# A change to a kernel

A Trainium2 kernel in raw Bass. Each change is traced through the code before it is run; then its result is given, and at the end why.

## The inputs

From the reference program:

~~~python
kernel_name = 'mk_adj_resnorm_d2_adj_r2_4a912c'
~~~

The reference program's inputs, by name, type and shape:

~~~text
x: float32 [5120, 64]
adj: float32 [5120, 5120]
L0_gnn_W_u: float32 [64, 64]
L0_gnn_diag_u: float32 [2048]
L0_gnn_par_u: float32 [2]
L0_gnn_W_i: float32 [64, 64]
L0_gnn_diag_i: float32 [3072]
L0_gnn_par_i: float32 [2]
L0_gnn_ln_gamma: float32 [64]
L0_gnn_ln_beta: float32 [64]
L1_gnn_t: float32 [1]
L1_gnn_B: float32 [64, 64]
L1_gnn_W1: float32 [65, 128]
L1_gnn_b1: float32 [128]
L1_gnn_W2: float32 [128, 64]
L1_gnn_b2: float32 [64]
~~~

## The kernel

This version passes the check below. Parts that the changes do not touch are left out, as marked.

~~~python
from contextlib import ExitStack
import concourse.bass as bass
from concourse import mybir
F32 = mybir.dt.float32
F32R = mybir.dt.float32r
ALU = mybir.AluOpType
ACT = mybir.ActivationFunctionType
AX = mybir.AxisListType
P = 128
D = 64
N = 5120
T = N // P
H = 128
USERS = 2048
LN_EPS = 1e-5
W = 256
NB = N // W
CH = W // P
G = 4
NG = T // G
RAW = NG
HN = G * P // 2
X_PARTS = [G, 3 * G, 6 * G, T]
ROUNDS = NG + 4
BLK = 32
Q = P // BLK
ROWS2 = 256
RB = ROWS2 // BLK
NG2 = N // ROWS2
PIECES = 2
QW = N // PIECES // Q
SETS = N // P
SETS_P = SETS // PIECES
SLOTS = 4
TJ = 10
TPP = SETS_P // TJ
TBUF = 3
ZB = 8
G2 = ROWS2 // P
OC = D + 1
BANK_YT, BANK_Y = 0, 1
BANK_T = 2
BANK_P2 = 6
BANK_XST, BANK_E = 6, 7
BANK_H = 2
BANK_X1T, BANK_HID, BANK_Z, BANK_U = 4, 5, 0, 1
BANK_ZM = 2
BANK_ACC = 6
BANK_OUT = 1
def build(nc, x, adj, W_u, diag_u, par_u, W_i, diag_i, par_i, ln_gamma, ln_beta, t, B, W1, b1, W2, b2, out):
    ctx = ExitStack()
    with ctx:
        def sb(name, shape, dt=F32, scope=ctx):
            return scope.enter_context(nc.sbuf_tensor(name, shape, dt))
        def sem(name):
            return ctx.enter_context(nc.semaphore(name))
        ps = ctx.enter_context(nc.psum_tensor("ps", [P, 8, 512], F32))
        ident = sb("ident", [P, P])
        X = sb("X", [P, T, D])
        hT = sb("hT", [P, N])
# ... lines 61 to 77 left out
        minus_half = sb("minus_half", [P, G])
        add_halves = sb("add_halves", [P, D])
        centre = sb("centre", [P, 2, D])
        BTc = sb("BTc", [D, D])
        w2c = sb("w2c", [H, D])
        b2c = sb("b2c", [P, D])
        csum = sb("csum", [P, 3])
        out_sel = sb("out_sel", [P, OC])
        yT = sb("yT", [P, W])
        y = sb("y", [P, CH, D])
        hid = sb("hid", [P, G * P])
        accT = sb("accT", [P, 2, ROWS2])
        with ExitStack() as first:
            raw = sb("raw", [P, RAW, G, W], scope=first)
            AT = sb("AT", [P, NG, CH, G * P], scope=first)
            E = sb("E", [P, T, D], scope=first)
        xs = hT[:, 0:2 * G * D].rearrange("p (s t d) -> p s t d", s=2, d=D)
        xsT = hT[0:D, 2 * G * D:2 * G * D + G * P]
        SCRATCH = 2 * G * D + G * P
        with ExitStack() as second:
            raw2 = sb("raw2", [P, SLOTS, RB, QW], scope=second)
            tt = sb("tt", [P, TBUF, TJ, ROWS2], scope=second)
            Z = sb("Z", [P, T, D], scope=second)
            Zm = sb("Zm", [P, SETS, D], scope=second)
            xS = sb("xS", [D, SETS, Q, BLK], scope=second)
            a = sb("a", [P, 2, G, D], scope=second)
            sq = sb("sq", [P, 2, G, D + 1], scope=second)
            sums = sb("sums", [P, G], scope=second)
            sqsum = sb("sqsum", [P, 2, G], scope=second)
            rstd = sb("rstd", [P, 2, G], scope=second)
            x1 = sb("x1", [P, 2, G, D], scope=second)
            ot = sb("ot", [P, G2, OC], scope=second)
            oz = sb("oz", [P, G2, D], scope=second)
            o = sb("o", [P, G2, D], scope=second)
            osq = sb("osq", [P, G2, D], scope=second)
            ovar = sb("ovar", [P, 3, G2], scope=second)
            eps_t = sb("eps_t", [P, G2], scope=second)
        R = X
        xT = hT[0:D, :]
        e_consts_in, consts_in = sem("e_consts_in"), sem("consts_in")
        x_in = [sem(f"x_in{i}") for i in range(len(X_PARTS))]
        diag_turned, diag_made, B_turned, BT_made = sem("diag_turned"), sem("diag_made"), sem("B_turned"), sem("BT_made")
        raw_in = [sem(f"raw_in{s}") for s in range(RAW)]
        id_zero, id_made = sem("id_zero"), sem("id_made")
        pp_made, hb_made = sem("pp_made"), sem("hb_made")
        xs_made, xs_turned, xsT_copied, e_mm, e_made = (sem(n) for n in ("xs_made", "xs_turned", "xsT_copied", "e_mm", "e_made"))
        x_doubled, base_made = sem("x_doubled"), sem("base_made")
        hT_zeroed, scratch_zeroed = sem("hT_zeroed"), sem("scratch_zeroed")
        t_done, at_ready = sem("t_done"), sem("at_ready")
        p1_done, yT_copied, y_turned = sem("p1_done"), sem("yT_copied"), sem("y_turned")
        y_ready = sem("y_ready")
        p2_done, h_added = sem("p2_done"), sem("h_added")
        add_made, centre_made, eps_set = sem("add_made"), sem("centre_made"), sem("eps_set")
        h_centred, sq1_made, sq1_summed, rstd1_ready, h_scaled = (
            sem(n) for n in ("h_centred", "sq1_made", "sq1_summed", "rstd1_ready", "h_scaled"))
        sq2_made, sq2_summed, rstd2_ready = sem("sq2_made"), sem("sq2_summed"), sem("rstd2_ready")
# ... lines 134 to 140 left out
        zm_mm, zm_copied = sem("zm_mm"), sem("zm_copied")
        raw2_sp = [sem(f"raw2_sp{c}") for c in range(SLOTS)]
        raw2_act = [sem(f"raw2_act{c}") for c in range(SLOTS)]
        tt_made, tt_read = sem("tt_made"), sem("tt_read")
        acc_copied, o_turned, ot_made = sem("acc_copied"), sem("o_turned"), sem("ot_made")
        oz_made, o_part, o_made, o_squared = sem("oz_made"), sem("o_part"), sem("o_made"), sem("o_squared")
        ovar_made, orstd_made, out_made = sem("ovar_made"), sem("orstd_made"), sem("out_made")
        stored = sem("stored")
        adj_cols = adj.rearrange("(g r p) c -> p g r c", r=G, p=P)
        out_v = out.rearrange("(t p) d -> p t d", p=P)
        x_v = x.rearrange("(t p) d -> p t d", p=P)
        UT = USERS // P
        E_CONSTS, CONSTS = 7, 8
        RSTD_SCALE = float(D) ** 0.5
        def quarter(n, q):
            m, c = n // PIECES, n % PIECES
            rows = adj[m * ROWS2:(m + 1) * ROWS2, (c * Q + q) * QW:(c * Q + q + 1) * QW]
            return rows.rearrange("(b r) c -> r b c", r=BLK)
        def load_quarter(eng, n, q, landed):
            eng.dma_start(raw2[q * BLK:(q + 1) * BLK, n % SLOTS, :, :], quarter(n, q)).then_inc(landed, 16)
        def wait_slot(eng, n):
            if n >= SLOTS:
                eng.wait_ge(tt_made, TPP * (n - SLOTS + 1))
            else:
                free = p1_done if n < SLOTS // 2 else p2_done
                eng.wait_ge(free, 2 * (NG * (NB - 1) + (n % 2 + 1) * NG // 2))
        def set_runs(g):
            runs, b = [], 0
            while b < G * Q:
                c, rest = divmod(g * G * Q + b, Q * SETS_P)
                q, j = divmod(rest, SETS_P)
                end = min(G * Q, b + SETS_P - j)
                runs.append((b, end, c * SETS_P + j, q))
                b = end
            return runs
        RUNS = [len(set_runs(g)) for g in range(NG)]
        def acc(m):
            return ps[:, BANK_ACC + m % 2, 0:ROWS2]
        block = ctx.enter_context(nc.Block())
        @block.sync
        def _(sp):
            def load_x(i):
                tiles = slice(X_PARTS[i - 1] if i else 0, X_PARTS[i])
                sp.dma_start(X[:, tiles, :], x_v[:, tiles, :]).then_inc(x_in[i], 16)
            def load_consts():
                with nc.allow_non_contiguous_dma("small constants, once"):
                    for dst, src in (
                        (gam[:, :], ln_gamma.partition_broadcast(P)),
                        (b2r[:, :], b2.partition_broadcast(P)),
                        (Bs[:, :], B),
                        (w1[:, :], W1[0:D, :]),
                        (w1t[:, :], W1[D:D + 1, :].rearrange("a h -> h a")),
                        (b1c[:, :], b1.rearrange("(h a) -> h a", a=1)),
                        (tc[:, :], t.partition_broadcast(P)),
                        (w2[:, :], W2),
                    ):
                        sp.dma_start(dst, src).then_inc(consts_in, 16)
            def load_block(J, peeled):
                first_col = J * W if peeled else sp.snap(J * W)
                for g in range(NG):
                    if peeled and 1 <= g < len(X_PARTS):
                        load_x(g)
                    if peeled and g == NG // 2:
                        load_consts()
                    s = g % RAW
                    if not peeled:
                        sp.wait_ge(p1_done, 2 * (NG * (J - 1) + g + 1))
                    sp.dma_start(raw[:, s, :, :], adj_cols[:, g, :, bass.ds(first_col, W)]).then_inc(raw_in[s], 16)
            load_x(0)
            with nc.allow_non_contiguous_dma("small constants, once"):
                sp.dma_start(wu[:, :], W_u).then_inc(e_consts_in, 16)
                sp.dma_start(wi[:, :], W_i).then_inc(e_consts_in, 16)
                sp.dma_start(pars[:, 0:2], par_u.partition_broadcast(P)).then_inc(e_consts_in, 16)
            load_block(0, True)
            with sp.Fori(1, NB) as J:
                load_block(J, False)
            def store(m):
                sp.wait_ge(out_made, m + 1)
                sp.dma_start(out_v[:, m * G2:(m + 1) * G2, :], R[:, m * G2:(m + 1) * G2, :]).then_inc(stored, 16)
            for n in range(PIECES * NG2):
                wait_slot(sp, n)
                for q in (0, 1):
                    load_quarter(sp, n, q, raw2_sp[n % SLOTS])
                if n % PIECES == PIECES - 1 and n // PIECES >= 4:
                    store(n // PIECES - 4)
            for m in range(NG2 - 4, NG2):
                store(m)
            sp.wait_ge(stored, 16 * NG2)
        @block.scalar
        def _(act):
            with nc.allow_non_contiguous_dma("small constants, once"):
# ... lines 232 to 236 left out
                ):
                    act.dma_start(dst, src).then_inc(e_consts_in, 16)
            def copy_xsT(g):
                act.wait_ge(xs_turned, g + 1)
                if g:
                    act.wait_ge(e_mm, g)
                act.copy(xsT, ps[0:D, BANK_XST, :]).then_inc(xsT_copied, 1)
            def copy_yT(J):
                act.wait_ge(p1_done, 2 * NG * J)
                act.copy(yT[:, :], ps[:, BANK_YT, 0:W]).then_inc(yT_copied, 1)
            def keep_tiles(J, peeled):
                for g in range(NG):
                    if peeled and g + 2 < NG:
                        copy_xsT(g + 2)
                    n = NG * J + g
                    act.wait_ge(t_done, n + 1)
                    if not peeled:
                        act.wait_ge(p2_done, 2 * (NG * (J - 1) + g + 1))
                    b0 = BANK_T + g % 2 * CH
                    act.copy(AT[:, g, :, :], ps[:, b0:b0 + CH, :]).then_inc(at_ready, 1)
            copy_xsT(0)
            copy_xsT(1)
            keep_tiles(0, True)
            with act.Fori(1, NB) as J:
                copy_yT(J)
                keep_tiles(J, False)
            copy_yT(NB)
            for i in range(ROUNDS):
                if 3 <= i < NG + 3:
                    g = i - 3
                    act.wait_ge(x1_turned, g + 1)
                    act.copy(xT[:, g * G * P:(g + 1) * G * P], ps[0:D, BANK_X1T, :]).then_inc(xT_copied, 1)
                    for b0, b1, set0, q in set_runs(g):
                        act.copy(xS[:, set0:set0 + b1 - b0, q, :],
                                 ps[0:D, BANK_X1T, b0 * BLK:b1 * BLK].rearrange("k (j c) -> k j c", c=BLK)).then_inc(xS_copied, 1)
                if i < NG:
                    act.wait_ge(h_centred, i + 1)
                    if i == 0:
                        act.wait_ge(eps_set, 2)
                    else:
                        act.wait_ge(sq1_summed, i)
                    hv = ps[:, BANK_H + i % 2, :].rearrange("p (t w d) -> p t w d", w=2, d=D)
# ... lines 279 to 285 left out
                if 3 <= i < NG + 3:
# ... lines 287 to 289 left out
                    act.wait_ge(z_mm, g + 1)
                    act.copy(Z[:, tiles, :], zv).then_inc(z_copied, 1)
                    act.wait_ge(hid_mm, g + 1)
                    if g == 0:
# ... lines 294 to 297 left out
            def load_piece(n):
                wait_slot(act, n)
                for q in (2, 3):
                    load_quarter(act, n, q, raw2_act[n % SLOTS])
# ... lines 302 to 307 left out
            def finish(m):
                act.wait_ge(tt_read, 2 * PIECES * TPP * (m + 1))
                if m >= 2:
                    act.wait_ge(o_turned, m - 1)
                act.copy(accT[:, m % 2, :], acc(m)).then_inc(acc_copied, 1)
                act.wait_ge(o_turned, m + 1)
                if m:
                    act.wait_ge(o_made, m)
                act.copy(ot[:, :, :], ps[:, BANK_OUT, 0:G2 * P].rearrange("p (r c) -> p r c", c=P)[:, :, 0:OC]).then_inc(ot_made, 1)
                act.wait_ge(o_made, m + 1)
                if m:
# ... lines 319 to 329 left out
        def _(pool):
            pool.memset(ident[:, :], 0.0).then_inc(id_zero, 1)
            pool.wait_ge(id_zero, 1)
            pool.affine_select(out=ident[:, :], in_=ident[:, :], compare_op=ALU.not_equal, fill=1.0, base=0,
                               pattern=[[-1, P]], channel_multiplier=1).then_inc(id_made, 1)
            pool.wait_ge(id_made, 1)
            pool.tensor_tensor(add_halves[:, :], ident[:, 0:D], ident[:, D:2 * D], ALU.add).then_inc(add_made, 1)
            pool.memset(minus_half[:, :], -0.5).then_inc(half_made, 1)
            pool.memset(hT[:, SCRATCH:N], 0.0).then_inc(hT_zeroed, 1)
            for g in range(NG):
                xg = X[:, g * G:(g + 1) * G, :]
# ... lines 341 to 343 left out
                pool.tensor_tensor(xg, xg, bet[:, :].unsqueeze(1).to_broadcast([P, G, D]), ALU.add).then_inc(base_made, 1)
            pool.wait_ge(p1_done, 2 * NB * NG)
            pool.wait_ge(base_made, NG)
            pool.wait_ge(half_made, 1)
# ... lines 348 to 350 left out
            def rstd_of(ln, ready):
                pool.tensor_tensor(rstd[:, ln, :], sqsum[:, ln, :], minus_half[:, :], ALU.pow).then_inc(ready, 1)
# ... lines 353 to 391 left out
        def _(dve):
# ... lines 393 to 398 left out
            def scale_x(g):
                if g * G in [0] + X_PARTS:
                    dve.wait_ge(x_in[([0] + X_PARTS).index(g * G)], 16)
                if g >= 2:
                    dve.wait_ge(xs_turned, g - 1)
                dve.tensor_tensor(xs[:, g % 2, :, :], X[:, g * G:(g + 1) * G, :],
                                  diag[:, g * G:(g + 1) * G].unsqueeze(2).to_broadcast([P, G, D]),
                                  ALU.mult).then_inc(xs_made, 1)
            def make_e(g):
                who = 0 if g * G < UT else 1
                dve.wait_ge(e_mm, g + 1)
                if g == 0:
                    dve.wait_ge(pp_made, 1)
                dve.scalar_tensor_tensor(E[:, g * G:(g + 1) * G, :].rearrange("p t d -> p (t d)"), ps[:, BANK_E, 0:G * D],
                                         pp[:, who:who + 1], X[:, g * G:(g + 1) * G, :].rearrange("p t d -> p (t d)"),
                                         ALU.mult, ALU.add).then_inc(e_made, 1)
            scale_x(0)
            scale_x(1)
            def make_y(J):
                dve.wait_ge(y_turned, J)
                yv = ps[:, BANK_Y, 0:CH * D].rearrange("p (k d) -> p k d", d=D)
                dve.tensor_copy(y[:, :, :], yv).then_inc(y_ready, 1)
            def add_h(J, g):
                dve.wait_ge(p2_done, 2 * (NG * (J - 1) + g + 1))
                cols = hT[:, g * G * P:(g + 1) * G * P]
                dve.tensor_tensor(cols, cols, ps[:, BANK_P2 + g % 2, :], ALU.add).then_inc(h_added, 1)
            def make_consts():
                dve.wait_ge(consts_in, 16 * CONSTS)
                dve.scalar_tensor_tensor(hbias[:, :], w1t[:, :], tc[:, 0:1], b1c[:, :], ALU.mult, ALU.add).then_inc(hb_made, 1)
                dve.wait_ge(add_made, 1)
                dve.tensor_scalar(centre[:, 0, :], add_halves[:, :], -1.0 / D, None, ALU.add).then_inc(centre_made, 1)
                dve.wait_ge(centre_made, 1)
                dve.tensor_tensor(centre[:, 1, :], centre[:, 0, :], gam[:, :], ALU.mult).then_inc(centre_made, 1)
            make_e(0)
            scale_x(2)
            for g in range(NG - 1):
                make_e(g + 1)
                if g == NG // 2:
                    make_consts()
                if g + 3 < NG:
                    scale_x(g + 3)
                if g + 2 == NG:
                    dve.wait_ge(e_made, NG)
                    dve.memset(hT[:, 0:SCRATCH], 0.0).then_inc(scratch_zeroed, 1)
            dve.wait_ge(B_turned, 1)
            dve.tensor_copy(BTs[:, :], ps[0:D, BANK_E, 0:D]).then_inc(BT_made, 1)
            dve.wait_ge(BT_made, 1)
            for i, part in enumerate((BTs[:, :], w2[:, :], b2r[:, :])):
                dve.tensor_reduce(csum[0:part.shape[0], i:i + 1], part, AX.X, ALU.add).then_inc(csums_made, 1)
            dve.wait_ge(csums_made, 3)
            for i, (dst, part) in enumerate(((BTc[:, :], BTs[:, :]), (w2c[:, :], w2[:, :]), (b2c[:, :], b2r[:, :]))):
                rows = part.shape[0]
                dve.scalar_tensor_tensor(dst, csum[0:rows, i:i + 1].to_broadcast([rows, D]), -1.0 / D, part,
                                         ALU.mult, ALU.add).then_inc(cent_made, 1)
            dve.tensor_copy(out_sel[:, 0:D - 1], add_halves[:, 0:D - 1]).then_inc(sel_made, 1)
            dve.tensor_scalar(out_sel[:, D - 1:D], add_halves[:, D - 1:D], -1.0, None, ALU.add).then_inc(sel_made, 1)
            dve.tensor_copy(out_sel[:, D:OC], add_halves[:, D - 1:D]).then_inc(sel_made, 1)
            dve.wait_ge(hT_zeroed, 1)
            dve.wait_ge(scratch_zeroed, 1)
            def block_work(J):
                make_y(J)
                for g in range(NG):
                    add_h(J, g)
            with dve.Fori(1, NB) as J:
                block_work(J)
            make_y(NB)
            def inner_sum(dst, src):
                return dve.tensor_reduce(dst, src, AX.X, ALU.add)
            wide = [P, G, D]
            add_h(NB, 0)
            for i in range(ROUNDS):
                if 1 <= i < NG + 1:
# ... lines 471 to 511 left out
                    inner_sum(sqsum[:, 1, :], sq[:, 1, :, :]).then_inc(sq2_summed, 1)
            for n in range(PIECES * NG2):
                slot = n % SLOTS
                dve.wait_ge(raw2_sp[slot], 32 * (n // SLOTS + 1))
                dve.wait_ge(raw2_act[slot], 32 * (n // SLOTS + 1))
                if n == 0:
                    dve.wait_ge(p1_done, 2 * NG * NB)
                for h in range(TPP):
                    v = n * TPP + h
                    if v >= TBUF:
                        dve.wait_ge(tt_read, 2 * (v - TBUF + 1))
                    blocks = raw2[:, slot, :, h * TJ * BLK:(h + 1) * TJ * BLK].rearrange("p b (j c) -> p j b c", c=BLK)
                    dve.transpose(tt[:, v % TBUF, :, :].rearrange("p j (b r) -> p j b r", r=BLK), blocks).then_inc(tt_made, 1)
        @block.tensor
        def _(pe):
            pe.wait_ge(id_made, 1)
            pe.wait_ge(e_consts_in, 16 * E_CONSTS)
            pe.transpose(ps[:, BANK_E, 0:T], diag_rows[:, :], ident[0:T, 0:T]).then_inc(diag_turned, 1)
            def turn_xs(g):
                pe.wait_ge(xs_made, g + 1)
                if g:
                    pe.wait_ge(xsT_copied, g)
                for r in range(G):
                    ins = pe.transpose(ps[0:D, BANK_XST, r * P:(r + 1) * P], xs[:, g % 2, r, :], ident[:, :])
                ins.then_inc(xs_turned, 1)
            def mm_e(g):
                pe.wait_ge(xsT_copied, g + 1)
                if g:
                    pe.wait_ge(e_made, g)
                else:
                    pe.wait_ge(diag_made, 1)
                w = wu if g * G < UT else wi
                for r in range(G):
                    ins = pe.matmul(ps[:, BANK_E, r * D:(r + 1) * D], xsT[:, r * P:(r + 1) * P], w[:, :],
                                    start=True, stop=True)
                ins.then_inc(e_mm, 1)
            turn_xs(0)
            mm_e(0)
            turn_xs(1)
            def turn_tiles(J, g, peeled):
                n = NG * J + g
                pe.wait_ge(raw_in[g], 16 * (J + 1))
                if not peeled or g >= 2:
                    pe.wait_ge(at_ready, n - 1)
                for k in range(CH):
                    for r in range(G):
                        ins = pe.transpose(ps[:, BANK_T + g % 2 * CH + k, r * P:(r + 1) * P],
                                           raw[:, g, r, k * P:(k + 1) * P], ident[:, :])
                ins.then_inc(t_done, 1)
            def mm_y(g):
                for r in range(G):
                    i = g * G + r
                    half = r % 2 * D
                    ins = pe.matmul(ps[half:half + D, BANK_YT, 0:W], E[:, i, :], raw[:, g, r, :],
                                    start=(i < 2), stop=(i >= T - 2))
                    if r >= G - 2:
                        ins.then_inc(p1_done, 1)
            def turn_y(J):
                pe.wait_ge(yT_copied, J)
                for k in range(CH):
                    ins = pe.matmul(ps[:, BANK_Y, k * D:(k + 1) * D], yT[:, k * P:(k + 1) * P], add_halves[:, :],
                                    start=True, stop=True)
                ins.then_inc(y_turned, 1)
            def mm_h(J, g):
                if g == 0:
                    pe.wait_ge(y_ready, J)
                pe.wait_ge(at_ready, NG * (J - 1) + g + 1)
                if g >= 2:
                    pe.wait_ge(h_added, NG * (J - 1) + g - 1)
                for c in range(2):
                    for k in range(CH):
                        ins = pe.matmul(ps[k * D:(k + 1) * D, BANK_P2 + g % 2, c * HN:(c + 1) * HN], y[:, k, :],
                                        AT[:, g, k, c * HN:(c + 1) * HN], start=True, stop=True)
                        if c:
                            ins.then_inc(p2_done, 1)
            def block_products(J):
                for g in range(NG):
                    turn_tiles(J, g, False)
                    if g == 0:
                        turn_y(J)
                    mm_y(g)
                    if g == 0:
                        mm_h(J, 0)
                    if g + 1 < NG:
                        mm_h(J, g + 1)
            for g in range(NG):
                if g == 0:
                    turn_tiles(0, 0, True)
                if g + 1 < NG:
                    mm_e(g + 1)
                if g:
                    turn_tiles(0, g, True)
                pe.wait_ge(e_made, g + 1)
                mm_y(g)
                if g + 2 < NG:
                    turn_xs(g + 2)
                elif g + 1 == NG:
                    pe.wait_ge(consts_in, 16 * CONSTS)
                    pe.transpose(ps[0:D, BANK_E, 0:D], Bs[:, :], ident[0:D, 0:D]).then_inc(B_turned, 1)
            pe.wait_ge(centre_made, 2)
            pe.wait_ge(cent_made, 3)
            pe.wait_ge(sel_made, 3)
            with pe.Fori(1, NB) as J:
                block_products(J)
            turn_y(NB)
            def centre_h(g):
                pe.wait_ge(h_added, NG * (NB - 1) + g + 1)
                if g >= 2:
                    pe.wait_ge(h_scaled, g - 1)
                elif g == 0:
                    pe.wait_ge(at_ready, NB * NG)
                for r in range(G):
                    i = g * G + r
                    ins = pe.matmul(ps[:, BANK_H + g % 2, r * P:(r + 1) * P], hT[:, i * P:(i + 1) * P],
                                    centre[:, :, :].rearrange("p w d -> p (w d)"), start=True, stop=True)
                ins.then_inc(h_centred, 1)
            def turn_x1(g):
                pe.wait_ge(x1_ready, g + 1)
                if g:
                    pe.wait_ge(xT_copied, g)
                    pe.wait_ge(xS_copied, sum(RUNS[:g]))
                for r in range(G):
                    ins = pe.transpose(ps[0:D, BANK_X1T, r * P:(r + 1) * P], x1[:, g % 2, r, :], ident[:, :])
                ins.then_inc(x1_turned, 1)
            def mm_z(g):
                pe.wait_ge(xT_copied, g + 1)
                if g:
                    pe.wait_ge(z_copied, g)
                for r in range(G):
                    ins = pe.matmul(ps[:, BANK_Z, r * D:(r + 1) * D], xT[:, (g * G + r) * P:(g * G + r + 1) * P], BTc[:, :],
                                    start=True, stop=True)
                ins.then_inc(z_mm, 1)
                if g:
                    pe.wait_ge(hid_made, g)
                pe.matmul(ps[:, BANK_HID, :], w1[:, :], xT[:, g * G * P:(g + 1) * G * P],
                          start=True, stop=True).then_inc(hid_mm, 1)
            def mm_u(g):
                pe.wait_ge(hid_made, g + 1)
                if g:
                    pe.wait_ge(r_ready, g)
                for r in range(G):
                    ins = pe.matmul(ps[:, BANK_U, r * D:(r + 1) * D], hid[:, r * P:(r + 1) * P], w2c[:, :],
                                    start=True, stop=True)
                ins.then_inc(u_mm, 1)
            mm_h(NB, 0)
            mm_h(NB, 1)
# ... lines 658 to 668 left out
            def make_zm(b):
                if b >= 2:
                    pe.wait_ge(zm_copied, b - 1)
                for i in range(ZB):
                    ins = pe.matmul(ps[:, BANK_ZM + b % 2, i * D:(i + 1) * D],
                                    xS[:, b * ZB + i, :, :].rearrange("k q c -> k (q c)"), BTc[:, :], start=True, stop=True)
                ins.then_inc(zm_mm, 1)
            def turn_out(m):
                pe.wait_ge(acc_copied, m + 1)
                if m:
                    pe.wait_ge(ot_made, m)
                for r in range(G2):
                    ins = pe.matmul(ps[:, BANK_OUT, r * P:r * P + OC], accT[:, m % 2, r * P:(r + 1) * P], out_sel[:, :],
                                    start=True, stop=True)
                ins.then_inc(o_turned, 1)
            pe.wait_ge(xS_copied, sum(RUNS))
            pe.wait_ge(h_scaled, NG)
            pe.wait_ge(sq1_made, NG)
            for b in range(SETS // ZB):
                make_zm(b)
            pe.wait_ge(r_ready, NG)
            pe.wait_ge(h_added, NG * NB)
            pe.wait_ge(ones_set, 1)
            pe.wait_ge(zm_copied, SETS // ZB)
            for m in range(NG2):
                if m >= 2:
                    pe.wait_ge(acc_copied, m - 1)
                for t in range(PIECES * TPP):
                    v = m * PIECES * TPP + t
                    pe.wait_ge(tt_made, v + 1)
                    for i in range(TJ):
                        k = t * TJ + i
                        half = k % 2 * D
                        ins = pe.matmul(acc(m)[half:half + D, :], Zm[:, k, :], tt[:, v % TBUF, i, :],
                                        start=(k < 2), stop=(k >= SETS - 2))
                        if i >= TJ - 2:
                            ins.then_inc(tt_read, 1)
                    if t == 1 and m:
                        turn_out(m - 1)
            turn_out(NG2 - 1)
_INS = ["x", "adj", "L0_gnn_W_u", "L0_gnn_diag_u", "L0_gnn_par_u", "L0_gnn_W_i", "L0_gnn_diag_i", "L0_gnn_par_i",
        "L0_gnn_ln_gamma", "L0_gnn_ln_beta", "L1_gnn_t", "L1_gnn_B", "L1_gnn_W1", "L1_gnn_b1", "L1_gnn_W2", "L1_gnn_b2"]
def kernel(**inputs):
# ... lines 712 to 717 left out
    for name in _INS:
        a = _np.ascontiguousarray(inputs[name])
        arrays[f"in_{name}_dram"] = a
        args.append(nc.dram_tensor(f"in_{name}_dram", a.shape, _mybir.dt.from_np(a.dtype), kind="ExternalInput").ap())
    args.append(nc.dram_tensor("out_0_dram", (N, D), F32, kind="ExternalOutput").ap())
# ... lines 723 to 726 left out
~~~

## The check

Each version is built for the chip and then run in the instruction-level simulator with its race detector on. The run must end, and the outputs must be finite and agree with the reference within bounds. A version can fail by a data race, a semaphore race, a deadlock, NaN or inf, wrong values, a read of memory that it has not written, or a refusal by the build. The simulator fills memory that was never written with NaN and refuses most reads of bytes that still belong to an earlier tile.

## Change 1, to the kernel above

~~~diff
--- before.py
+++ after.py
@@ -13,13 +13,23 @@
 H = 128
 USERS = 2048
 LN_EPS = 1e-5
-W = 256
+W = 512
 NB = N // W
 CH = W // P
 G = 4
 NG = T // G
-RAW = NG
+RAW = NG // 2
 HN = G * P // 2
+WC = W // 2
+TURN_AT = {0: 2, 3: 5, 6: 8, 9: 9}
+VGROUPS = sorted(TURN_AT)
+PGROUPS = [g for g in range(NG) if g not in TURN_AT]
+NV, NP = len(VGROUPS), len(PGROUPS)
+HALVES = 2
+RQ = 4
+QC = W // 4
+RB1 = G * P // HALVES // 32
+H_FREE = 2
 X_PARTS = [G, 3 * G, 6 * G, T]
 ROUNDS = NG + 4
 BLK = 32
@@ -38,8 +48,9 @@
 ZB = 8
 G2 = ROWS2 // P
 OC = D + 1
-BANK_YT, BANK_Y = 0, 1
+BANK_YT = 0
 BANK_T = 2
+BANK_Y = BANK_T + 3
 BANK_P2 = 6
 BANK_XST, BANK_E = 6, 7
 BANK_H = 2
@@ -83,23 +94,25 @@
         b2c = sb("b2c", [P, D])
         csum = sb("csum", [P, 3])
         out_sel = sb("out_sel", [P, OC])
-        yT = sb("yT", [P, W])
-        y = sb("y", [P, CH, D])
         hid = sb("hid", [P, G * P])
         accT = sb("accT", [P, 2, ROWS2])
         with ExitStack() as first:
             raw = sb("raw", [P, RAW, G, W], scope=first)
-            AT = sb("AT", [P, NG, CH, G * P], scope=first)
+            rawq = sb("rawq", [P, RQ, RB1, QC], scope=first)
+            AT = sb("AT", [P, NP, CH, G * P], scope=first)
+            VT = sb("VT", [P, NV, CH, G * P], scope=first)
             E = sb("E", [P, T, D], scope=first)
+            yT = sb("yT", [P, 2, W], scope=first)
+            y = sb("y", [P, 2, CH, D], scope=first)
         xs = hT[:, 0:2 * G * D].rearrange("p (s t d) -> p s t d", s=2, d=D)
         xsT = hT[0:D, 2 * G * D:2 * G * D + G * P]
         SCRATCH = 2 * G * D + G * P
         with ExitStack() as second:
-            raw2 = sb("raw2", [P, SLOTS, RB, QW], scope=second)
-            tt = sb("tt", [P, TBUF, TJ, ROWS2], scope=second)
             Z = sb("Z", [P, T, D], scope=second)
             Zm = sb("Zm", [P, SETS, D], scope=second)
             xS = sb("xS", [D, SETS, Q, BLK], scope=second)
+            raw2 = sb("raw2", [P, SLOTS, RB, QW], scope=second)
+            tt = sb("tt", [P, TBUF, TJ, ROWS2], scope=second)
             a = sb("a", [P, 2, G, D], scope=second)
             sq = sb("sq", [P, 2, G, D + 1], scope=second)
             sums = sb("sums", [P, G], scope=second)
@@ -122,8 +135,11 @@
         pp_made, hb_made = sem("pp_made"), sem("hb_made")
         xs_made, xs_turned, xsT_copied, e_mm, e_made = (sem(n) for n in ("xs_made", "xs_turned", "xsT_copied", "e_mm", "e_made"))
         x_doubled, base_made = sem("x_doubled"), sem("base_made")
-        hT_zeroed, scratch_zeroed = sem("hT_zeroed"), sem("scratch_zeroed")
+        hT_zeroed = sem("hT_zeroed")
         t_done, at_ready = sem("t_done"), sem("at_ready")
+        rawq_sp = [sem(f"rawq_sp{c}") for c in range(RQ)]
+        rawq_act = [sem(f"rawq_act{c}") for c in range(RQ)]
+        vt_made = sem("vt_made")
         p1_done, yT_copied, y_turned = sem("p1_done"), sem("yT_copied"), sem("y_turned")
         y_ready = sem("y_ready")
         p2_done, h_added = sem("p2_done"), sem("h_added")
@@ -148,6 +164,7 @@
         stored = sem("stored")
         adj_cols = adj.rearrange("(g r p) c -> p g r c", r=G, p=P)
         out_v = out.rearrange("(t p) d -> p t d", p=P)
+        adj_v = adj.rearrange("(m b r) c -> r m b c", b=RB1, r=BLK)
         x_v = x.rearrange("(t p) d -> p t d", p=P)
         UT = USERS // P
         E_CONSTS, CONSTS = 7, 8
@@ -158,12 +175,24 @@
             return rows.rearrange("(b r) c -> r b c", r=BLK)
         def load_quarter(eng, n, q, landed):
             eng.dma_start(raw2[q * BLK:(q + 1) * BLK, n % SLOTS, :, :], quarter(n, q)).then_inc(landed, 16)
+        def load_vgroup(eng, J, first_col, v, quarters, landed):
+            for h in range(HALVES):
+                u = HALVES * v + h
+                slot = u % RQ
+                if not (isinstance(J, int) and HALVES * NV * J + u < RQ):
+                    eng.wait_ge(vt_made, HALVES * NV * J + u - RQ + 1)
+                for q in quarters:
+                    src = adj_v[:, VGROUPS[v] * HALVES + h, :, bass.ds(first_col + q * QC, QC)]
+                    eng.dma_start(rawq[q * BLK:(q + 1) * BLK, slot, :, :], src).then_inc(landed[slot], 16)
+        def vgroup_in(eng, J, u, landed):
+            eng.wait_ge(landed[u % RQ], 32 * (HALVES * NV // RQ * J + u // RQ + 1))
         def wait_slot(eng, n):
             if n >= SLOTS:
                 eng.wait_ge(tt_made, TPP * (n - SLOTS + 1))
             else:
-                free = p1_done if n < SLOTS // 2 else p2_done
-                eng.wait_ge(free, 2 * (NG * (NB - 1) + (n % 2 + 1) * NG // 2))
+                if n == 0:
+                    eng.wait_ge(vt_made, HALVES * NV * NB)
+                eng.wait_ge(p2_done, 2 * (NG * (NB - 1) + (2, 5, 9, 9)[n]))
         def set_runs(g):
             runs, b = [], 0
             while b < G * Q:
@@ -204,8 +233,14 @@
                         load_consts()
                     s = g % RAW
                     if not peeled:
-                        sp.wait_ge(p1_done, 2 * (NG * (J - 1) + g + 1))
+                        sp.wait_ge(p1_done, 2 * (NG * J + g - RAW + 1))
+                    elif g >= RAW:
+                        sp.wait_ge(p1_done, 2 * (g - RAW + 1))
                     sp.dma_start(raw[:, s, :, :], adj_cols[:, g, :, bass.ds(first_col, W)]).then_inc(raw_in[s], 16)
+                    if not peeled and g == 1:
+                        load_vgroup(sp, J - 1, sp.snap((J - 1) * W), NV - 1, (0, 1), rawq_sp)
+                    if g >= RAW and g - RAW < NV - 1:
+                        load_vgroup(sp, J, first_col, g - RAW, (0, 1), rawq_sp)
             load_x(0)
             with nc.allow_non_contiguous_dma("small constants, once"):
                 sp.dma_start(wu[:, :], W_u).then_inc(e_consts_in, 16)
@@ -214,6 +249,7 @@
             load_block(0, True)
             with sp.Fori(1, NB) as J:
                 load_block(J, False)
+            load_vgroup(sp, NB - 1, (NB - 1) * W, NV - 1, (0, 1), rawq_sp)
             def store(m):
                 sp.wait_ge(out_made, m + 1)
                 sp.dma_start(out_v[:, m * G2:(m + 1) * G2, :], R[:, m * G2:(m + 1) * G2, :]).then_inc(stored, 16)
@@ -243,24 +279,47 @@
                 act.copy(xsT, ps[0:D, BANK_XST, :]).then_inc(xsT_copied, 1)
             def copy_yT(J):
                 act.wait_ge(p1_done, 2 * NG * J)
-                act.copy(yT[:, :], ps[:, BANK_YT, 0:W]).then_inc(yT_copied, 1)
+                act.copy(yT[:, 0, :].rearrange("p (c w) -> p c w", c=2), ps[:, BANK_YT:BANK_YT + 2, 0:WC]).then_inc(yT_copied, 1)
+                by_quarter = yT[:, 1, :].rearrange("p (j q c) -> p q j c", q=Q, c=BLK)
+                for c in range(2):
+                    act.copy(by_quarter[:, 2 * c:2 * c + 2, :, :],
+                             ps[:, BANK_YT + c, 0:WC].rearrange("p (q j c) -> p q j c", q=2, c=BLK)).then_inc(yT_copied, 1)
+            def copy_y(J):
+                act.wait_ge(y_turned, J)
+                act.copy(y[:, :, :, :], ps[:, BANK_Y, :].rearrange("p (v k d) -> p v k d", v=2, d=D)).then_inc(y_ready, 1)
             def keep_tiles(J, peeled):
+                first_col = J * W if peeled else act.snap(J * W)
+                if not peeled:
+                    load_vgroup(act, J, first_col, 0, (2, 3), rawq_act)
+                    copy_yT(J)
+                    copy_y(J)
                 for g in range(NG):
                     if peeled and g + 2 < NG:
                         copy_xsT(g + 2)
-                    n = NG * J + g
-                    act.wait_ge(t_done, n + 1)
-                    if not peeled:
-                        act.wait_ge(p2_done, 2 * (NG * (J - 1) + g + 1))
-                    b0 = BANK_T + g % 2 * CH
-                    act.copy(AT[:, g, :, :], ps[:, b0:b0 + CH, :]).then_inc(at_ready, 1)
+                    if g in PGROUPS:
+                        n = NP * J + PGROUPS.index(g)
+                        if not peeled:
+                            act.wait_ge(p2_done, 2 * (NG * (J - 1) + g + 1))
+                        for u in range(2):
+                            act.wait_ge(t_done, 2 * n + u + 1)
+                            b0 = BANK_T + 2 * u
+                            act.copy(AT[:, PGROUPS.index(g), 2 * u:2 * u + 2, :],
+                                     ps[:, b0:b0 + 2, :]).then_inc(at_ready, 1)
+                    if peeled and g == 0:
+                        load_vgroup(act, 0, 0, 0, (2, 3), rawq_act)
+                    if g == 0:
+                        load_vgroup(act, J, first_col, 1, (2, 3), rawq_act)
+                    if g == 4:
+                        load_vgroup(act, J, first_col, 2, (2, 3), rawq_act)
+                    if g == 6:
+                        load_vgroup(act, J, first_col, 3, (2, 3), rawq_act)
             copy_xsT(0)
             copy_xsT(1)
             keep_tiles(0, True)
             with act.Fori(1, NB) as J:
-                copy_yT(J)
                 keep_tiles(J, False)
             copy_yT(NB)
+            copy_y(NB)
             for i in range(ROUNDS):
                 if 3 <= i < NG + 3:
                     g = i - 3
@@ -414,10 +473,14 @@
                                          ALU.mult, ALU.add).then_inc(e_made, 1)
             scale_x(0)
             scale_x(1)
-            def make_y(J):
-                dve.wait_ge(y_turned, J)
-                yv = ps[:, BANK_Y, 0:CH * D].rearrange("p (k d) -> p k d", d=D)
-                dve.tensor_copy(y[:, :, :], yv).then_inc(y_ready, 1)
+            def turn_vgroup(J, v):
+                for h in range(HALVES):
+                    u = HALVES * v + h
+                    vgroup_in(dve, J, u, rawq_sp)
+                    vgroup_in(dve, J, u, rawq_act)
+                    blocks = rawq[:, u % RQ, :, :].rearrange("p b (j c) -> p j b c", c=BLK)
+                    rows = slice(h * RB1 * BLK, (h + 1) * RB1 * BLK)
+                    dve.transpose(VT[:, v, :, rows].rearrange("p j (b r) -> p j b r", r=BLK), blocks).then_inc(vt_made, 1)
             def add_h(J, g):
                 dve.wait_ge(p2_done, 2 * (NG * (J - 1) + g + 1))
                 cols = hT[:, g * G * P:(g + 1) * G * P]
@@ -437,9 +500,13 @@
                     make_consts()
                 if g + 3 < NG:
                     scale_x(g + 3)
+                for v in range(NV - 1):
+                    if TURN_AT[VGROUPS[v]] == g:
+                        turn_vgroup(0, v)
                 if g + 2 == NG:
                     dve.wait_ge(e_made, NG)
-                    dve.memset(hT[:, 0:SCRATCH], 0.0).then_inc(scratch_zeroed, 1)
+                    dve.memset(hT[:, 0:SCRATCH // 2], 0.0).then_inc(h_added, 1)
+                    dve.memset(hT[:, SCRATCH // 2:SCRATCH], 0.0).then_inc(h_added, 1)
             dve.wait_ge(B_turned, 1)
             dve.tensor_copy(BTs[:, :], ps[0:D, BANK_E, 0:D]).then_inc(BT_made, 1)
             dve.wait_ge(BT_made, 1)
@@ -453,15 +520,17 @@
             dve.tensor_copy(out_sel[:, 0:D - 1], add_halves[:, 0:D - 1]).then_inc(sel_made, 1)
             dve.tensor_scalar(out_sel[:, D - 1:D], add_halves[:, D - 1:D], -1.0, None, ALU.add).then_inc(sel_made, 1)
             dve.tensor_copy(out_sel[:, D:OC], add_halves[:, D - 1:D]).then_inc(sel_made, 1)
+            turn_vgroup(0, NV - 1)
             dve.wait_ge(hT_zeroed, 1)
-            dve.wait_ge(scratch_zeroed, 1)
+            dve.wait_ge(h_added, H_FREE)
             def block_work(J):
-                make_y(J)
                 for g in range(NG):
                     add_h(J, g)
+                    for v in range(NV):
+                        if TURN_AT[VGROUPS[v]] == g:
+                            turn_vgroup(J, v)
             with dve.Fori(1, NB) as J:
                 block_work(J)
-            make_y(NB)
             def inner_sum(dst, src):
                 return dve.tensor_reduce(dst, src, AX.X, ALU.add)
             wide = [P, G, D]
@@ -515,7 +584,7 @@
                 dve.wait_ge(raw2_sp[slot], 32 * (n // SLOTS + 1))
                 dve.wait_ge(raw2_act[slot], 32 * (n // SLOTS + 1))
                 if n == 0:
-                    dve.wait_ge(p1_done, 2 * NG * NB)
+                    dve.wait_ge(p2_done, 2 * NG * NB)
                 for h in range(TPP):
                     v = n * TPP + h
                     if v >= TBUF:
@@ -549,60 +618,73 @@
             mm_e(0)
             turn_xs(1)
             def turn_tiles(J, g, peeled):
-                n = NG * J + g
-                pe.wait_ge(raw_in[g], 16 * (J + 1))
-                if not peeled or g >= 2:
-                    pe.wait_ge(at_ready, n - 1)
-                for k in range(CH):
-                    for r in range(G):
-                        ins = pe.transpose(ps[:, BANK_T + g % 2 * CH + k, r * P:(r + 1) * P],
-                                           raw[:, g, r, k * P:(k + 1) * P], ident[:, :])
-                ins.then_inc(t_done, 1)
-            def mm_y(g):
-                for r in range(G):
-                    i = g * G + r
-                    half = r % 2 * D
-                    ins = pe.matmul(ps[half:half + D, BANK_YT, 0:W], E[:, i, :], raw[:, g, r, :],
-                                    start=(i < 2), stop=(i >= T - 2))
-                    if r >= G - 2:
-                        ins.then_inc(p1_done, 1)
+                i = PGROUPS.index(g)
+                n = NP * J + i
+                raw_ready(J, g)
+                for u in range(2):
+                    if not peeled or i:
+                        pe.wait_ge(at_ready, 2 * n + u - 1)
+                    for k in (2 * u, 2 * u + 1):
+                        for r in range(G):
+                            ins = pe.transpose(ps[:, BANK_T + k, r * P:(r + 1) * P],
+                                               raw[:, g % RAW, r, k * P:(k + 1) * P], ident[:, :])
+                    ins.then_inc(t_done, 1)
+            def raw_ready(J, g):
+                pe.wait_ge(raw_in[g % RAW], 16 * (NG // RAW * J + g // RAW + 1))
+            def mm_y(J, g):
+                raw_ready(J, g)
+                for r in range(0, G, 2):
+                    for c in range(2):
+                        for half in range(2):
+                            i = g * G + r + half
+                            ins = pe.matmul(ps[half * D:(half + 1) * D, BANK_YT + c, 0:WC], E[:, i, :],
+                                            raw[:, g % RAW, r + half, c * WC:(c + 1) * WC],
+                                            start=(i < 2), stop=(i >= T - 2))
+                            if r == G - 2 and c == 1:
+                                ins.then_inc(p1_done, 1)
             def turn_y(J):
-                pe.wait_ge(yT_copied, J)
-                for k in range(CH):
-                    ins = pe.matmul(ps[:, BANK_Y, k * D:(k + 1) * D], yT[:, k * P:(k + 1) * P], add_halves[:, :],
-                                    start=True, stop=True)
+                pe.wait_ge(at_ready, 2 * NP * J)
+                for v in range(2):
+                    pe.wait_ge(yT_copied, 3 * J + 2 * v - 2)
+                    for k in range(CH):
+                        ins = pe.matmul(ps[:, BANK_Y, (v * CH + k) * D:(v * CH + k + 1) * D], yT[:, v, k * P:(k + 1) * P],
+                                        add_halves[:, :], start=True, stop=True)
                 ins.then_inc(y_turned, 1)
             def mm_h(J, g):
                 if g == 0:
                     pe.wait_ge(y_ready, J)
-                pe.wait_ge(at_ready, NG * (J - 1) + g + 1)
-                if g >= 2:
-                    pe.wait_ge(h_added, NG * (J - 1) + g - 1)
+                if g in PGROUPS:
+                    i, v, src = PGROUPS.index(g), 0, AT
+                    pe.wait_ge(at_ready, 2 * (NP * (J - 1) + i + 1))
+                else:
+                    i, v, src = VGROUPS.index(g), 1, VT
+                    pe.wait_ge(vt_made, HALVES * (NV * (J - 1) + i + 1))
+                pe.wait_ge(h_added, H_FREE + NG * (J - 1) + g - 1)
                 for c in range(2):
                     for k in range(CH):
-                        ins = pe.matmul(ps[k * D:(k + 1) * D, BANK_P2 + g % 2, c * HN:(c + 1) * HN], y[:, k, :],
-                                        AT[:, g, k, c * HN:(c + 1) * HN], start=True, stop=True)
-                        if c:
+                        half = k % 2 * D
+                        ins = pe.matmul(ps[half:half + D, BANK_P2 + g % 2, c * HN:(c + 1) * HN], y[:, v, k, :],
+                                        src[:, i, k, c * HN:(c + 1) * HN], start=(k < 2), stop=(k >= CH - 2))
+                        if c and k >= CH - 2:
                             ins.then_inc(p2_done, 1)
             def block_products(J):
                 for g in range(NG):
-                    turn_tiles(J, g, False)
+                    if g in PGROUPS:
+                        turn_tiles(J, g, False)
                     if g == 0:
                         turn_y(J)
-                    mm_y(g)
-                    if g == 0:
-                        mm_h(J, 0)
-                    if g + 1 < NG:
-                        mm_h(J, g + 1)
+                    if 0 < g < NG - 1:
+                        mm_h(J, g)
+                    mm_y(J, g)
+                    if g in (0, NG - 1):
+                        mm_h(J, g)
             for g in range(NG):
-                if g == 0:
-                    turn_tiles(0, 0, True)
                 if g + 1 < NG:
                     mm_e(g + 1)
-                if g:
+                if g in PGROUPS:
                     turn_tiles(0, g, True)
                 pe.wait_ge(e_made, g + 1)
-                mm_y(g)
+                mm_y(0, g)
                 if g + 2 < NG:
                     turn_xs(g + 2)
                 elif g + 1 == NG:
@@ -615,11 +697,11 @@
                 block_products(J)
             turn_y(NB)
             def centre_h(g):
-                pe.wait_ge(h_added, NG * (NB - 1) + g + 1)
+                pe.wait_ge(h_added, H_FREE + NG * (NB - 1) + g + 1)
                 if g >= 2:
                     pe.wait_ge(h_scaled, g - 1)
                 elif g == 0:
-                    pe.wait_ge(at_ready, NB * NG)
+                    pe.wait_ge(at_ready, 2 * NB * NP)
                 for r in range(G):
                     i = g * G + r
                     ins = pe.matmul(ps[:, BANK_H + g % 2, r * P:(r + 1) * P], hT[:, i * P:(i + 1) * P],
@@ -687,7 +769,7 @@
             for b in range(SETS // ZB):
                 make_zm(b)
             pe.wait_ge(r_ready, NG)
-            pe.wait_ge(h_added, NG * NB)
+            pe.wait_ge(h_added, H_FREE + NG * NB)
             pe.wait_ge(ones_set, 1)
             pe.wait_ge(zm_copied, SETS // ZB)
             for m in range(NG2):
~~~

### Trace

1. Hunks in order.
 - Constants: `W` 512, so NB=10 and CH=4. `RAW` 5, VGROUPS [0,3,6,9], PGROUPS [1,2,4,5,7,8], NV=4, NP=6, RQ=4, QC=128, RB1=8, H_FREE=2.
 - Banks: YT uses 0-1, T uses 2-5, Y moves to 5.
 - SBUF: `yT`, `y` move into scope `first`, doubled; `rawq`, `VT` are new; AT is reshaped; in `second`, `raw2`, `tt` go after `Z`, `Zm`, `xS`.
 - Semaphores: `scratch_zeroed` goes; `rawq_sp/act`, `vt_made` come; `h_added` gains two increments.
 - `adj_v`, `load_vgroup`, `vgroup_in`, new `wait_slot` thresholds.
 - SP: raw ring of 5 and quarter loads. ACT: split `copy_yT`, `copy_y`, tile copies for PGROUPS, quarter loads.
 - DVE: `turn_vgroup`, two memsets, `make_y` removed, first-`tt` wait changed. PE: `turn_tiles`, `mm_y`, `turn_y`, `mm_h`, block order, `centre_h` and final waits.

2. Sizes per partition, scope `first`:
 - raw 5·4·512·4 = 40960, at 0-40960.
 - rawq 4·8·128·4 = 16384, to 57344.
 - AT 6·4·512·4 = 49152, to 106496.
 - VT 32768, to 139264; E 10240, to 149504.
 - yT 2·512·4 = 4096, to 153600; y 2·4·64·4 = 2048, to 155648.

 Scope `second`:
 - Z 0-10240, Zm to 20480, xS to 40960.
 - raw2 4·8·640·4 = 81920, to 122880; tt 3·10·256·4 = 30720, to 153600.
 - a 2·4·64·4 = 2048, to 155648; then sq and the small ones, ending near 161950.

 The larger scope is unchanged in size, and the permanent area loses 1536 B. Space is no problem. Both scopes start at the same address, as the old `wait_slot` also presumes.

3. Are the aliases of `raw2` and `tt` covered? Slot 0 (40960-61440) lies over rawq and AT index 0 (group 1): `vt_made >= 80` and p2_done for 90+2 groups cover it. Slot 1 (to 81920) covers AT indices 0-2, last group 4: 90+5. Slot 2 (to 102400) covers indices 3-5, last group 8: 90+9. Slot 3 covers AT index 5 and VT 0-1 (groups 0, 3): 90+9. `tt` covers VT 2-3, E and yT: `dve.wait_ge(p2_done, 2 * NG * NB)` comes after every reader. Z, Zm and xS lie over raw; the last `turn_y(NB)` follows `copy_yT(NB)`, which waits for all of p1_done, so raw has been read before the tail fills them. These close.

4. What of `a`, at 153600-155648? It lies exactly over `y`: `a[:, 0]` over `y[:, 0]`, `a[:, 1]` over `y[:, 1]` (1024 B each). Formerly `first` ended at 40960+40960+10240 = 92160 and `a` started at 153600, so nothing aliased it; `y` itself was permanent. So no old wait was needed for `a` against `y`. Who reads `y` last? `mm_h(NB, g)` for g = 0..9 with `y[:, v, k, :]`. Two calls stand before the rounds: `mm_h(NB, 0)`, `mm_h(NB, 1)`; the rest fall in left-out lines 658-668. They are paced by `pe.wait_ge(h_added, H_FREE + NG * (NB - 1) + g - 1)`: mm_h(NB,9) needs h_added 2+90+8, the add of group 7.

5. When is `a` first written? The rounds of lines 279-285 and 471-511 are left out, so the exact line is unseen. Its shape [P, 2, G, D], double-buffered beside `x1`, `sq` and `rstd`, fits per-group layer-norm data. The visible frame is a pipeline: `add_h(NB, 0)` stands before `for i in range(ROUNDS)`, group 0's x1 is already turned and copied by ACT at i = 3, and groups are staggered one round each. Later adds are inside the rounds. So `a[:, 0]` for group 0 would be written in the first few rounds, while mm_h(NB, g) for later groups still reads `y`. No printed change adds a wait between the two; the only new tail wait on p2_done sits before `tt` and in `wait_slot`, which is not ahead of the DVE rounds. An ACT or DVE write to `a` is held by h_centred or rstd1_ready of early groups, and none of these implies mm_h(NB,9) has finished.

6. PSUM checks. `turn_y` writes bank 5 after `at_ready >= 2*NP*J`, when all tile copies are done. The next tile turn into bank 5 is group 1's; `mm_h(J, 0)` has waited `y_ready >= J` before it. Banks 0-1: `turn_y` waits yT_copied up to 3J before `mm_y(J, 0)` starts over them. In `mm_h`, c=0 finishes all four k before c=1 starts; the Trainium skill's PSUM page says a first matmul clears bits over the bank and written quadrants, not data, so the c=0 sums survive. Halves 0-63 and 64-127 are different quadrants. Closed.

7. Does the quarter order match? rawq holds column q·128+j·32+c on partitions q·32 to q·32+31, and after transposition it is in VT[j] at q·32+c. `by_quarter` writes yT[:,1] in j,q,c order. It agrees.

8. Deadlock at the ring? Block J=1: ACT's v=0 load waits vt_made 5 and 6, supplied by turn v=2 in DVE's peeled loop; v=1 waits 7, 8, supplied by `turn_vgroup(0, NV - 1)`, whose ACT half was issued at g==6 of block 0 and SP half at J=1, g==1. At g==4, v=2 waits 9, 10: turn v=0 after add_h(1,2), already fed by mm_h(1,2). At g==6, v=3 waits 11, 12: turn v=1 after add_h(1,5). The last SP load is after the loop. No cycle. VT reuse: turn v at TURN_AT >= its own group, after that add_h's p2_done wait.

9. h_added: mm_h(1,0) waits 1, mm_h(1,1) waits 2, both memsets on one engine in order; DVE also waits `H_FREE` before adding. Raw ring: SP waits p1_done of the group five earlier, and PE turns that slot before its mm_y. Counts agree.

10. Weighing: everything printed closes except `a` over `y`. The author's thresholds account for the aliases through byte 153600 and stop there. The left-out rounds could only rescue it by writing `a` after all of mm_h(NB, ·), which the per-group pipeline makes unlikely. The forecast is an unordered write of `a` against PE reads of `y`, reported by the race detector before the damaged last-block sums reach the comparison as wrong values.

Verdict before the run: it fails with a data race (chance of passing: 14 in 100).

### Result

The version failed with a data race.

~~~text
RaceCondition: Single-core race (core 0)
WRITE(a) without proper synchronization with prior op READ(y) which is PE instruction #2667, but this WRITE is only synchronized with PE instructions through #2662.
Prior Instruction I-3136 :  PE Matmult out=[dt.float32@ps_set+3328:[[4096, 64], [1, 256]]] in=[dt.float32@AT_set+2304:[[12288, 128], [1, 256]], dt.float32@y_set:[[512, 128], [1, 64]]] start_tensor_calc=True stop_tensor_calc=False tile_size=(128, 64) tile_position=(0, 0) 
Current Instruction I-1863 : DVE TensorScalarPtr wait:S[rstd1_ready]>=1 out=[dt.float32@a_set:[[512, 128], [1, 256]]] in=[dt.float32@ps_set+1088:[[4096, 128], [128, 4], [1, 64]], 8, dt.float32@rstd_set:[[8, 128], [1, 4], [0, 64]]] op0=AluOpType.mult reverse0=False op1=AluOpType.mult reverse1=False apply_transpose=False is_tensor_scalar_addr=False is_scalar_tensor_tensor=True is_tensor_tensor_scan=False negate_second_output=False  update:S[h_scaled]++1
~~~

## Trying a fix

Steps 4 and 5 found this. The DVE write covers `a[:, 0]` (`a_set`, `h_scaled`), ordered only through PE #2662; #2667 reads `y[:, 0, 0]` and AT index 1, hence `mm_h(NB, 2)`, `c=1`. Making `y` permanent again removes the overlap without delaying the rounds.

~~~diff
--- before.py
+++ after.py
@@ -97,4 +97,5 @@
         hid = sb("hid", [P, G * P])
         accT = sb("accT", [P, 2, ROWS2])
+        y = sb("y", [P, 2, CH, D])
         with ExitStack() as first:
             raw = sb("raw", [P, RAW, G, W], scope=first)
@@ -104,5 +105,4 @@
             E = sb("E", [P, T, D], scope=first)
             yT = sb("yT", [P, 2, W], scope=first)
-            y = sb("y", [P, 2, CH, D], scope=first)
         xs = hT[:, 0:2 * G * D].rearrange("p (s t d) -> p s t d", s=2, d=D)
         xsT = hT[0:D, 2 * G * D:2 * G * D + G * P]
~~~

Scope `first` now ends at 153600, exactly where `a` begins; everything below keeps its offset and its waits. The permanent area grows by 2048 B, a net 512 B over the original kernel. Beside a larger scope near 161950 B and roughly 40 KB of permanent tensors, that should fit 208 KiB. The remaining risk is a tail fault that the race hid, or wrong values from the new column order, which step 7 checked. Chance of passing: 88 in 100.

The patched version passed the check.

The pass confirms that `y` fits in permanent space and that no hidden tail fault stopped the check; the patched version was not run on a chip. The estimate of roughly 40 KB of permanent tensors rested partly on left-out lines 61 to 77. The patch cures the fault and adds no wait. It gives up only the sharing of 2048 B; `yT` stays under `tt`, guarded by the `p2_done` wait.

## Why change 1 failed

The rule comes from the message: one engine's overwrite must be synchronised with another engine's earlier read of the same bytes. Before the change `y` was permanent, so `a` needed no wait against it.

A chip could be harmed: the Trainium skill's architecture page says engines run in parallel, synchronise only through semaphores, and unsynced access to the same memory is a real hazard. Actual damage was not run.

The trace in hindsight. The forecast was right. Steps 2 and 4 found the overlap: `y` and `a` both start at byte 153600 of their scopes, so "It lies exactly over `y`". Step 5 found the missing order, but it rested on the left-out rounds and left open whether ACT or DVE writes `a`; the message shows that the reported write is DVE's. The patched version keeps the rest of the change as it was, and the check raised nothing on what steps 3 and 6 to 9 closed.

To carry over. When a change moves buffers in or between scopes that share bytes, add up both scopes' offsets and check that, on the shared bytes, the first write to the new buffer is ordered, directly or through other waits, after the last read and write of the old one.
